# A change to a kernel

A Trainium2 kernel in raw Bass. Each change is traced through the code before it is run; then its result is given, and at the end why.

## The reference

~~~python
import numpy as np
import jax
import jax.numpy as jnp
def _softmax(x, axis=-1):
    return jax.nn.softmax(x, axis=axis)
def _gelu(x):
    return jax.nn.gelu(x, approximate=True)
def _silu(x):
    return jax.nn.silu(x)
def _sigmoid(x):
    return jax.nn.sigmoid(x)
def _layernorm(x, axis=-1, eps=1e-05):
    m = jnp.mean(x, axis=axis, keepdims=True)
    v = jnp.var(x, axis=axis, keepdims=True)
    return (x - m) / jnp.sqrt(v + eps)
def _scatter_add(tgt, idx, src, axis=0):
    return tgt.at[idx].add(src)
def _segment_sum(src, seg, n):
    return jax.ops.segment_sum(src, seg, n)
kernel_name = 'mk_adj_preln_d1_adj_r2_eeea70'
def setup_inputs(seed: int=0):
    np.random.seed(seed)
    _w = jnp.asarray
    def _rec_inputs():
        import jax
        import jax.numpy as jnp
        _gk = jax.random.key(seed)
        x = -0.0005207 + 1.001 * jax.random.normal(jax.random.fold_in(_gk, 1), (4096, 128), jnp.float32)
        _a = jax.random.bernoulli(jax.random.fold_in(_gk, 2), 0.00195312, (4096, 4096))
        adj = _a.astype(jnp.int32)
        return (x, adj)
    x, adj = _rec_inputs()
    def _L0_gnn_setup():
        import jax, jax.numpy as jnp
        import numpy as np
        ALPHA = 0.2
        MASK_VAL = -9000000000000000.0
        key = jax.random.key(seed)
        k1, k2, k3, k4 = jax.random.split(key, 4)
        N, Fin, Fout = (4096, 128, 128)
        h = jax.random.normal(k1, (N, Fin), dtype=jnp.float32)
        adj = jax.random.randint(k2, (N, N), 0, 2, dtype=jnp.int32)
        W = jax.random.normal(k3, (Fin, Fout), dtype=jnp.float32) * 0.06
        a = jax.random.normal(k4, (2 * Fout, 1), dtype=jnp.float32) * 0.06
        return {'h': h, 'adj': adj, 'W': W, 'a': a}
    _L0_gnn_all = _L0_gnn_setup()
    _L0_gnn_in = {k: v for k, v in _L0_gnn_all.items() if k in ('W', 'a')}
    del _L0_gnn_all
    return {'x': x, 'adj': adj, 'L0_gnn_W': _L0_gnn_in['W'], 'L0_gnn_a': _L0_gnn_in['a']}
def reference(x, adj, L0_gnn_W, L0_gnn_a):
    import jax
    import jax.numpy as jnp
    def _L0_gnn_ref(h, adj, W, a):
        import jax, jax.numpy as jnp
        import numpy as np
        ALPHA = 0.2
        MASK_VAL = -9000000000000000.0
        Fout = W.shape[1]
        Wh = h @ W
        a1, a2 = (a[:Fout, 0], a[Fout:, 0])
        e = (Wh @ a1)[:, None] + (Wh @ a2)[None, :]
        e = jnp.where(e > 0, e, ALPHA * e)
        e = jnp.where(adj > 0, e, MASK_VAL)
        attention = jax.nn.softmax(e, axis=1)
        h_prime = attention @ Wh
        return jax.nn.elu(h_prime)
    h = jnp.maximum(_layernorm(x, axis=-1), 0.0)
    x = x + _L0_gnn_ref(h, adj, L0_gnn_W, L0_gnn_a)
    return x
_drawn_inputs = setup_inputs
def setup_inputs(seed=0):
    import zlib
    import numpy as np
    out = dict(_drawn_inputs(seed))
    spreads = {}
    factors = {}
    for name, (base, spread) in spreads.items():
        noise = np.random.default_rng([zlib.crc32(name.encode()), seed]).standard_normal(out[name].shape)
        drawn = base * np.exp(spread * noise) if base else spread * noise
        out[name] = jnp.asarray(drawn.astype(out[name].dtype))
    for name, factor in factors.items():
        out[name] = (out[name] * factor).astype(out[name].dtype)
    return out
~~~

## The kernel

This version passes the check below. Parts that the changes do not touch are left out, as marked.

~~~python
from contextlib import ExitStack
import math
import concourse.bass as bass
from concourse import mybir
ALU = mybir.AluOpType
ACT = mybir.ActivationFunctionType
AX = mybir.AxisListType
F32 = mybir.dt.float32
F16 = mybir.dt.float16
BF16 = mybir.dt.bfloat16
I32 = mybir.dt.int32
U32 = mybir.dt.uint32
U8 = mybir.dt.uint8
P = 128
BT = 4
BLOCK = BT * P
CT = 2 * BT
CHUNK = CT * P
# ... lines 19 to 28 left out
RING = 4
WORDS = 4
PT = 3
def bass_graph_attention(nc: bass.Bass, x: bass.AP, adj: bass.AP, w: bass.AP, a: bass.AP, out: bass.AP):
    N, F = x.shape
    T = N // P
    NB = N // BLOCK
    G = NB // 2
    C = N // CHUNK
    U = NB
    V = F + 1
    W2 = F + 2
    VP = 160
    LO, HI = 0, 1
    BANKS = ((0, 3), (3, 6), (6, 8))
# ... lines 44 to 49 left out
    with ExitStack() as ctx:
# ... lines 51 to 54 left out
        def sem(name):
            return ctx.enter_context(nc.semaphore(name))
        x_sb = sb("x_sb", [P, T, F], F32)
        raw = sb("raw", [P, RING, CT, BLOCK], I32)
        mask = sb("mask", [P, RING, CT, BLOCK], U8)
        words = sb("words", [P, WORDS, CHUNK], F32)
        g_row = sb("g_row", [P, N], F32)
        val = sb("val", [P, T, 2, VP], F16)
        wh_sb = sb("wh_sb", [P, T, W2], F32)
        h_t = sb("h_t", [P, 4, BLOCK], F32)
        hn = sb("hn", [P, 2, BT, F], F32)
        v32 = sb("v32", [P, 2, CT, F], F32)
        num = sb("num", [P, CT, V], F32)
        hp = sb("hp", [P, CT, F], F32)
        neg = sb("neg", [P, CT, F], F32)
        pos = v32[:, 0]
# ... lines 71 to 74 left out
        ident_b = sb("ident_b", [P, P], BF16)
        log_weight = sb("log_weight", [P, 1], F32)
        log_value = sb("log_value", [P, 1], F32)
        step_bias = sb("step_bias", [P, 1], F32)
# ... lines 79 to 91 left out
        rz = sb("rz", [P, CT], F32)
        ones = sb("ones", [P, 1], F32)
        squares = sb("squares", [P, G], F32)
# ... lines 95 to 108 left out
        acc = ps("acc", [P, 4, 512], F32)
        mask_t = ps("mask_t", [P, 2, 2, 512], F32)
        aux = acc[:, 3, :]
# ... lines 112 to 115 left out
        maskt_bytes = mask_t[:].bitcast(U8).rearrange("p s h (i e) -> p s h i e", e=2)
        def acc_tile(t):
            return acc[:, t // PT, (t % PT) * V:(t % PT + 1) * V]
        def acc_bank(k):
            t0, t1 = BANKS[k]
            return acc[:, k, 0:(t1 - t0) * V].rearrange("p (t v) -> p t v", v=V)
        def projected(bank, n):
            return bank[:, 0:n * W2].rearrange("p (t f) -> p t f", f=W2)
# ... lines 124 to 132 stand in the diff
        first_bytes = sem("first_bytes")
        act_bytes = sem("act_bytes")
        turned = sem("turned")
# ... lines 136 to 140 left out
        consts = sem("consts")
# ... lines 142 to 147 left out
        hn_act = sem("hn_act")
# ... lines 149 to 154 left out
        ht_ready = sem("ht_ready")
        wh_ps = sem("wh_ps")
        wh_ready = sem("wh_ready")
        exps_ready = sem("exps_ready")
        word_ready = sem("word_ready")
        v32_first = sem("v32_first")
        v32_ready = sem("v32_ready")
        vh_ready = sem("vh_ready")
        vh_first = sem("vh_first")
        vl_first = sem("vl_first")
        vl_ready = sem("vl_ready")
        z_ready = sem("z_ready")
        spread_ps = sem("spread_ps")
        grow_ready = sem("grow_ready")
        wh_sum = sem("wh_sum")
# ... lines 170 to 175 left out
        ex_ready = sem("ex_ready")
        sum_ready = sem("sum_ready")
        res_ready = sem("res_ready")
# ... lines 179 to 186 stand in the diff
        squares_ready = sem("squares_ready")
        check_ready = sem("check_ready")
        check_ps = sem("check_ps")
# ... lines 190 to 208 left out
        def wait_bank(engine, c, k):
            if k < 2:
                engine.wait_ge(acc_done, 2 * c + k + 1)
            else:
                engine.wait_ge(words_free, U * BT * (c + 1))
        @block.sync
        def _(sp):
            def load_x(b):
# ... lines 217 to 237 stand in the diff
            sp.dma_start(out_v[C - 1, :, 0, 0:3], last[:, 0:3]).then_inc(out_done, 16)
            sp.wait_ge(last_res, 2)
            sp.dma_start(out_v[C - 1, :, 0, 3:4], last[:, 3:4]).then_inc(out_done, 16)
            sp.dma_start(out_v[C - 1, :, 1, 0:2], last[:, 4:6]).then_inc(out_done, 16)
            sp.wait_ge(last_res, 3)
            sp.dma_start(out_v[C - 1, :, 1, 2:4], last[:, 6:8]).then_inc(out_done, 16)
            sp.wait_ge(general_ready, 1)
            with sp.If(sp.value_load(general[0:1, 0:1], min_val=0, max_val=1) > 0):
                sp.wait_ge(out_done, 16 * OUT_DMAS)
                with sp.Fori(0, NB) as b:
                    with sp.Fori(0, BT) as q:
                        sp.wait_ge(gen_res, b * BT + q + 1)
# ... lines 250 to 262 left out
        def _(pool):
# ... lines 264 to 268 left out
            nc.gpsimd.tensor_copy(ident_b[:], ident[:]).then_inc(ident_ready, 1)
            nc.gpsimd.memset(ones[:], 1.0)
            nc.gpsimd.memset(seed_row[:], SEED).then_inc(consts, 1)
            pool.sem_inc(hp_ready, 1)
            def inverse_deviation(i, t0, t1):
                pool.wait_ge(var_ready, i + 1)
                nc.gpsimd.tensor_tensor(half_rstd[:, t0:t1], var4[:, t0:t1], minus_half[:, 0:t1 - t0], ALU.pow).then_inc(rstd_ready, 1)
# ... lines 276 to 282 stand in the diff
            def values(b):
                tt = slice(b * BT, (b + 1) * BT)
                nc.gpsimd.tensor_tensor(v32[:, b % 2, 0:BT], wh_sb[:, tt, 0:F], dv[:, tt].unsqueeze(2).broadcast_to([P, BT, F]), ALU.mult
                                        ).then_inc(v32_ready, 1)
                pool.wait_ge(v32_ready, b)
                nc.gpsimd.tensor_copy(val[:, tt, 0, 0:F], v32[:, b % 2, 0:BT]).then_inc(vh_ready, 1)
                pool.wait_ge(vh_ready, b)
# ... lines 290 to 323 stand in the diff
                                        ).then_inc(hp_ready, 1)
                pool.wait_ge(hp_ready, c + 2)
                pool.nop(nofuse=True)
                nc.gpsimd.tensor_scalar(neg[:], hp[:], 0.0, None, ALU.min).then_inc(neg_ready, 1)
# ... lines 328 to 348 stand in the diff
            act.dma_start(w_sb[:, 0:F], w).then_inc(w_in, 16)
            act.dma_start(a_sb[:], a.rearrange("(k o) e -> k (o e)", k=2)).then_inc(w_in, 16)
            act.wait_ge(consts, 6)
            nc.scalar.activation(warm[:], warm[:], ACT.Exp).then_inc(warm_ready, 1)
            def centre(b):
                act.wait_ge(mean_in, b + 1 if b < 2 else b // 2 + 2)
                if b >= 2:
                    act.wait_ge(ht_ps, b - 1)
                for q in range(2) if b >= 2 else range(2, BT):
                    t = b * BT + q
                    last = nc.scalar.activation(hn[:, b % 2, q], x_sb[:, t], ACT.Identity, scale=-2.0, bias=twice[:, t:t + 1])
                last.then_inc(hn_act, 1)
            def rectify(b):
# ... lines 362 to 364 left out
                nc.scalar.activation(h_t[:, b % 4], turned_bank(b), ACT.Relu, scale=-1.0).then_inc(ht_ready, 1)
            def exponentials(g0, g1):
                act.wait_ge(wh_ready, 3 * g1)
                tt = slice(g0 * CT, g1 * CT)
                f1, f2 = (wh_sb[:, tt, F + u] for u in range(2))
                for row, f, scale, bias in ((gq[:, 0, tt], f1, -B, log_weight), (gq[:, 1, tt], f2, B, log_weight),
                                            (dv[:, tt], f2, ALPHA, log_value)):
                    nc.scalar.activation(row, f, ACT.Exp, scale=scale, bias=bias[:, 0:1]).then_inc(exps_ready, 1)
            def first_high_values():
                act.wait_ge(v32_first, 1)
                nc.scalar.copy(val[:, 0:BT, 0, 0:F], v32[:, 0, 0:BT]).then_inc(vh_first, 1)
            def to_bytes(c, u, k):
                n = c * U + u
# ... lines 378 to 393 stand in the diff
            act.wait_ge(wt_ps, 1)
            nc.scalar.copy(wa_t[:], aux[:, 0:W2]).then_inc(wt_ready, 1)
            rectify(0)
# ... lines 397 to 440 stand in the diff
                nc.scalar.activation(neg[:], neg[:], ACT.Exp).then_inc(ex_ready, 1)
            def store(c):
                act.wait_ge(res_ready, c + 1)
                act.dma_start(out_v[c].rearrange("p b q f -> p b (q f)"),
                              x_sb[:, group(c)].rearrange("p (b q) f -> p b (q f)", b=2)).then_inc(out_done, 16)
            for c in range(1, C):
# ... lines 447 to 452 stand in the diff
                        to_bytes(c, u, k)
                store(c - 1)
            nc.scalar.activation(warm[:], warm[:], ACT.Exp).then_inc(warm_ready, 1)
# ... lines 456 to 462 stand in the diff
                for t in range(t0, t1):
                    last = nc.scalar.activation(neg[:, t], num[:, t, 0:F], ACT.Exp, scale=rz[:, t:t + 1])
                last.then_inc(last_ex, 1)
            act.wait_ge(general_ready, 1)
            with act.If(act.value_load(general[0:1, 0:1], min_val=0, max_val=1) > 0):
                act.sem_inc(gen_row, 1)
                with act.Fori(0, T) as t:
                    act.wait_ge(gen_spread, t + 1)
                    nc.scalar.copy(f2_row[:, bass.ds(t * P, P)], acc[:, 1, 0:P]).then_inc(gen_row, 1)
# ... lines 472 to 478 left out
        def _(dve):
            links = [0]
            def link(ins):
                links[0] += 1
                ins.then_inc(dve_chain, 1)
# ... lines 484 to 490 stand in the diff
                dve.wait_ge(x_in[b], 16)
# ... lines 492 to 500 stand in the diff
                nc.vector.scalar_tensor_tensor(var4[:, tt], spread_sq[:, tt], 4.0 / F, apart[:, tt], ALU.mult, ALU.add
                                               ).then_inc(var_ready, 1)
            def centre(b):
                dve.wait_ge(mean_in, b + 1)
                for q in range(2):
                    t = b * BT + q
                    last = nc.vector.tensor_scalar(hn[:, b % 2, q], x_sb[:, t], -2.0, twice[:, t:t + 1], ALU.mult, ALU.add)
                last.then_inc(hn_dve, 1)
            def keep_projected(g, k):
                t0, t1 = BANKS[k]
                tt = slice(g * CT + t0, g * CT + t1)
                dve.wait_ge(wh_ps, 3 * g + k + 1)
                dve.wait_ge(rstd_ready, g + 2 if g else 1 + (t1 > BT))
                nc.vector.tensor_tensor(wh_sb[:, tt], projected(projected_bank(g, k), t1 - t0),
                                        half_rstd[:, tt].unsqueeze(2).broadcast_to([P, t1 - t0, W2]), ALU.mult).then_inc(wh_ready, 1)
            def make_words(g0, g1, exps):
                tt = slice(g0 * CT, g1 * CT)
                dve.wait_ge(exps_ready, exps - 1)
                link(nc.vector.tensor_scalar(gq_hi[:, :, tt].bitcast(U32), gq[:, :, tt].bitcast(U32), 0xFFFFE000, None,
                                             ALU.bitwise_and))
                nc.vector.tensor_copy(gq_word_h[:, :, tt, HI], gq_hi[:, :, tt]).then_inc(word_ready, 1)
                nc.vector.tensor_tensor(gq_word_h[:, :, tt, LO], gq[:, :, tt], gq_hi[:, :, tt], ALU.subtract).then_inc(word_ready, 1)
            def split_weights_sums(g0, g1, exps):
                tt = slice(g0 * CT, g1 * CT)
                dve.wait_ge(exps_ready, exps)
                link(nc.vector.tensor_copy(val[:, tt, 0, F], dv[:, tt]))
                nc.vector.tensor_tensor(val[:, tt, 1, F], dv[:, tt], val[:, tt, 0, F], ALU.subtract).then_inc(z_ready, 1)
            def first_values():
# ... lines 529 to 537 stand in the diff
                    if q == 0:
                        dve.wait_ge(turned, n + 1)
                if n >= 1:
                    dve.wait_ge(words_free, 4 * n + q - WORDS + 1)
                t = u * BT + q
                nc.vector.scalar_tensor_tensor(words[:, q], g_row[:, c * CHUNK:(c + 1) * CHUNK], gq_word[:, 1, t:t + 1],
                                               maskt_bytes[:, u % 2, q // 2, :, q % 2], ALU.max, ALU.mult).then_inc(words_ready, 1)
            def take_sums(c):
                dve.wait_ge(hp_ready, c + 1)
                for k, (t0, t1) in enumerate(BANKS):
                    wait_bank(dve, c, k)
                    nc.vector.tensor_tensor(num[:, t0:t1], acc_bank(k), seed_row[:].unsqueeze(1).broadcast_to([P, t1 - t0, V]), ALU.add
                                            ).then_inc(acc_free, 1)
                dve.wait_ge(acc_free, 3 * c + 3)
                nc.vector.reciprocal(rz[:], num[:, :, F]).then_inc(rz_ready, 1)
            def result(c):
                dve.wait_ge(ex_ready, c + 1)
                dve.wait_ge(sum_ready, c + 1)
                nc.vector.scalar_tensor_tensor(x_sb[:, group(c)], neg[:], -1.0, hp[:], ALU.add, ALU.add
# ... lines 557 to 605 stand in the diff
            dve.wait_ge(mean_ready, 1)
            for c in range(1, C):
                dve.wait_ge(grow_ready, 2 * c + 2)
                for u in range(U):
                    for q in range(BT):
                        weights(c, u, q)
# ... lines 612 to 615 left out
            dve.wait_ge(squares_ready, G)
# ... lines 617 to 622 left out
            nc.vector.tensor_reduce(check[:, 1:2], squares[:], AX.X, ALU.add).then_inc(check_ready, 1)
            last = (C - 1) * CT
            def last_result(k):
                t0, t1 = BANKS[k]
                dve.wait_ge(last_ex, k + 1)
                nc.vector.scalar_tensor_tensor(x_sb[:, last + t0:last + t1], neg[:, t0:t1], 1.0, hp[:, t0:t1], ALU.min, ALU.add
                                               ).then_inc(last_res, 1)
            dve.wait_ge(less_one, 1)
            for k, (t0, t1) in enumerate(BANKS):
                dve.wait_ge(acc_done, 2 * (C - 1) + k + 1)
                link(nc.vector.tensor_tensor(num[:, t0:t1], acc_bank(k), seed_row[:].unsqueeze(1).broadcast_to([P, t1 - t0, V]), ALU.add))
                nc.vector.reciprocal(rz[:, t0:t1], num[:, t0:t1, F]).then_inc(last_rz, 1)
            dve.wait_ge(last_rz, 3)
# ... lines 636 to 644 stand in the diff
            nc.vector.tensor_scalar(outside[:, 0:1], aux[0:1, 0:1], P * (W + G) - 0.5, None, ALU.is_lt)
            link(nc.vector.tensor_scalar(outside[:, 1:2], aux[0:1, 1:2], N * F * VALUE_RMS ** 2, None, ALU.is_lt))
            link(nc.vector.tensor_tensor(general[:], outside[:, 0:1], outside[:, 1:2], ALU.max))
# ... lines 648 to 650 left out
            with dve.If(dve.value_load(general[0:1, 0:1], min_val=0, max_val=1) > 0):
# ... lines 652 to 654 left out
                with dve.Fori(0, T) as t:
# ... lines 656 to 684 left out
                    nc.vector.scalar_tensor_tensor(res_tile, neg_tile, -1.0, pos_tile, ALU.add, ALU.add).then_inc(gen_res, 1)
        @block.tensor
        def _(pe):
            pe.wait_ge(ident_ready, 3)
            pe.wait_ge(consts, 6)
            def turn_x(b):
                if b < 2:
# ... lines 692 to 713 stand in the diff
                    last = nc.tensor.matmul(bank[:, t - t0], h_t[:, (2 * g + t // BT) % 4, (t % BT) * P:(t % BT + 1) * P], w_sb[:],
# ... lines 715 to 732 stand in the diff
                    for t in range(CT):
                        last = nc.tensor.transpose(maskt_pairs[:, u % 2, h, t * P:(t + 1) * P], mask_pairs[:, u % RING, t, :, h], ident_b[:])
                last.then_inc(turned, 1)
            def product(c, u, q):
                n = c * U + u
                first = (u, q) == (0, 0)
                pe.wait_ge(words_ready, 4 * n + q + 1)
                tile = u * BT + q
# ... lines 741 to 747 stand in the diff
                    low = words_h[:, q, t * P:(t + 1) * P, LO]
                    nc.tensor.matmul(acc_tile(t), high, val[:, tile, 0, 0:V], start=first and t % PT == 0, stop=False, skip_group_check=True)
                    nc.tensor.matmul(acc_tile(t), high, val[:, tile, 1, 0:V], start=False, stop=False, skip_group_check=True)
                    last = nc.tensor.matmul(acc_tile(t), low, val[:, tile, 0, 0:V], start=False, stop=False, skip_group_check=True)
                    if (u, q) == (U - 1, BT - 1) and t in (2, 5):
                        last.then_inc(acc_done, 1)
                last.then_inc(words_free, 1)
            def last_product():
                product(C - 1, U - 1, 0)
                for t in range(CT):
                    for q in range(1, BT):
                        if t == 0:
                            pe.wait_ge(words_ready, BT * (C * U - 1) + q + 1)
                        tile = (U - 1) * BT + q
                        high = words_h[:, q, t * P:(t + 1) * P, HI]
                        low = words_h[:, q, t * P:(t + 1) * P, LO]
                        nc.tensor.matmul(acc_tile(t), high, val[:, tile, 0, 0:V], start=False, stop=False, skip_group_check=True)
                        nc.tensor.matmul(acc_tile(t), high, val[:, tile, 1, 0:V], start=False, stop=False, skip_group_check=True)
# ... lines 766 to 833 stand in the diff
                    if (c, u) == (C - 1, U - 1):
                        last_product()
                    else:
# ... lines 837 to 842 stand in the diff
            pe.wait_ge(general_ready, 1)
            with pe.If(pe.value_load(general[0:1, 0:1], min_val=0, max_val=1) > 0):
                for t in range(T):
                    pe.wait_ge(gen_row, t + 1)
                    nc.tensor.transpose(acc[:, 1, 0:P], wh_sb[:, t, F + 1:W2].broadcast_to([P, P]), ident[:]).then_inc(gen_spread, 1)
                pe.wait_ge(gen_row, T + 1)
                with pe.Fori(0, T) as t:
                    pe.wait_ge(gen_exp, t + 1)
                    for half in range(2):
                        pe.wait_ge(gen_copied, 2 * t + half + 1)
                        for i in range(T // 2):
                            j = half * T // 2 + i
                            last = nc.tensor.transpose(acc[:, i // 4, (i % 4) * P:(i % 4 + 1) * P], score[:, j * P:(j + 1) * P], ident[:])
# ... lines 856 to 858 left out
                    for j in range(T):
                        last = nc.tensor.matmul(mask_t[:, 1, 1, 0:F], weights_t[:, j], wh_sb[:, j, 0:F], start=(j == 0), stop=(j == T - 1))
# ... lines 861 to 881 left out
~~~

## The check

Each version is built for the chip and then run in the instruction-level simulator with its race detector on. The run must end, and the outputs must be finite and agree with the reference within bounds. A version can fail by a data race, a semaphore race, a deadlock, NaN or inf, wrong values, a read of memory that it has not written, or a refusal by the build. The simulator fills memory that was never written with NaN and refuses most reads of bytes that still belong to an earlier tile. The race detector takes semaphore waits and drains, with what follows from them, as order. Queue order serves between TensorE's matmuls and transposes, except in the row-tile case below; on another engine it does not order a compute instruction's write after an earlier compute instruction's read, whatever the distance. It also counts as data races, when nothing orders them, two engines on one PSUM bank and 32-partition quadrant, reads included; two matmuls from different row tiles of one tiling mode into one bank and quadrant; and two Pool instructions in which different Q7 cores both read or both write the same 16 partitions, the cores being counted from each operand's start partition. A wait on an engine's compute instruction covers its earlier compute instructions. Most reads of SBUF or PSUM bytes last written under another tensor's name are refused, padding included.

## Change 1, to the kernel above

~~~diff
--- before.py
+++ after.py
@@ -124,9 +124,11 @@
         def group(g):
             return slice(g * CT, (g + 1) * CT)
         def turned_bank(b):
-            return mask_t[:, 1, b % 2, :] if b < 6 else aux
+            return mask_t[:, 1, b % 2, :] if b < 4 else aux
         def projected_bank(g, k):
-            return acc[:, k, :] if g < 3 else aux
+            if g == 0:
+                return acc[:, k, :]
+            return mask_t[:, 1, k - 1, :] if g == 1 and k >= 1 else aux
         x_in = [sem(f"x_in{b}") for b in range(NB)]
         w_in = sem("w_in")
         raw_in = [[sem(f"raw_in{s}_{k}") for k in range(2)] for s in range(RING)]
@@ -179,8 +181,6 @@
         less_one = sem("less_one")
         last_rz = sem("last_rz")
         last_pos = sem("last_pos")
-        pool_pos = sem("pool_pos")
-        last_sum = sem("last_sum")
         last_ex = sem("last_ex")
         last_res = sem("last_res")
         out_done = sem("out_done")
@@ -217,21 +217,15 @@
                 sp.dma_start(x_sb[:, b * BT:(b + 1) * BT, :], x_v[b]).then_inc(x_in[b], 16)
             def load_raw(n, k):
                 sp.dma_start(raw[:, n % RING, k * BT:(k + 1) * BT], adj_v[n // U, k, n % U]).then_inc(raw_in[n % RING][k], 16)
-            for b in range(4):
-                load_x(b)
-            for k in range(2):
-                load_raw(0, k)
-            for b in range(4, 6):
-                load_x(b)
-            for n in range(1, C * U):
-                if n == 2:
-                    for b in range(6, NB):
-                        load_x(b)
+            for n in range(C * U):
+                if n < G:
+                    load_x(2 * n)
+                    load_x(2 * n + 1)
                 for k in range(2):
-                    if n == RING:
-                        sp.wait_ge(first_bytes, k + 1)
-                    elif n > RING:
-                        sp.wait_ge(act_bytes, 2 * (n - RING) + k - 1)
+                    if (n, k) == (RING, 0):
+                        sp.wait_ge(first_bytes, 1)
+                    elif n >= RING:
+                        sp.wait_ge(act_bytes, 2 * (n - RING) + k)
                     load_raw(n, k)
             last = x_sb[:, (C - 1) * CT:C * CT]
             sp.wait_ge(last_res, 1)
@@ -276,7 +270,7 @@
             def centre(b):
                 pool.wait_ge(mean_in, b // 2 + 2)
                 pool.wait_ge(ht_ps, b - 1)
-                for q in range(2 if b < 6 else 0, BT):
+                for q in range(2, BT):
                     t = b * BT + q
                     last = nc.gpsimd.tensor_scalar(hn[:, b % 2, q], x_sb[:, t], -2.0, twice[:, t:t + 1], ALU.mult, ALU.add)
                 last.then_inc(hn_pool, 1)
@@ -290,34 +284,35 @@
                 nc.gpsimd.tensor_tensor(val[:, tt, 1, 0:F], v32[:, b % 2, 0:BT], val[:, tt, 0, 0:F], ALU.subtract).then_inc(vl_ready, 1)
             inverse_deviation(0, 0, BT)
             inverse_deviation(1, BT, CT)
-            for g in (1, 2):
-                centre(2 * g)
-                centre(2 * g + 1)
-                inverse_deviation(g + 1, g * CT, (g + 1) * CT)
-                if g == 1:
-                    pool.wait_ge(z_ready, 1)
-                    pool.wait_ge(first_bytes, 2)
-                    values(1)
+            pool.wait_ge(vh_first, 1)
+            nc.gpsimd.tensor_tensor(val[:, 0:BT, 1, 0:F], v32[:, 0, 0:BT], val[:, 0:BT, 0, 0:F], ALU.subtract).then_inc(vl_first, 1)
+            centre(2)
+            centre(3)
+            inverse_deviation(2, CT, 2 * CT)
+            values(1)
             pool.wait_ge(z_ready, 2)
             values(2)
             values(3)
+            centre(4)
+            centre(5)
+            inverse_deviation(3, 2 * CT, 3 * CT)
             centre(6)
             centre(7)
             inverse_deviation(4, 3 * CT, 4 * CT)
+            pool.wait_ge(z_ready, 3)
             values(4)
             values(5)
-            pool.wait_ge(z_ready, 3)
+            nc.gpsimd.tensor_tensor(hp[:], wh_sb[:, group(0), 0:F], wh_sb[:, group(1), 0:F], ALU.add).then_inc(wh_sum, 1)
+            pool.wait_ge(wh_sum, 1)
+            nc.gpsimd.tensor_tensor(hp[:], hp[:], wh_sb[:, group(2), 0:F], ALU.add).then_inc(wh_sum, 1)
+            pool.wait_ge(z_ready, 4)
             values(6)
             values(7)
-            pool.wait_ge(vl_ready, NB - 1)
-            total = v32[:, 0]
-            nc.gpsimd.tensor_tensor(total, wh_sb[:, group(0), 0:F], wh_sb[:, group(1), 0:F], ALU.add).then_inc(wh_sum, 1)
-            for g in range(2, G):
-                pool.wait_ge(wh_sum, g - 1)
-                nc.gpsimd.tensor_tensor(total, total, wh_sb[:, group(g), 0:F], ALU.add).then_inc(wh_sum, 1)
+            pool.wait_ge(wh_sum, 2)
+            nc.gpsimd.tensor_tensor(hp[:], hp[:], wh_sb[:, group(3), 0:F], ALU.add).then_inc(wh_sum, 1)
             for i, n in enumerate((4, 2, 1)):
                 pool.wait_ge(wh_sum, G - 1 + i)
-                nc.gpsimd.tensor_tensor(total[:, 0:n], total[:, 0:n], total[:, n:2 * n], ALU.add).then_inc(wh_sum, 1)
+                nc.gpsimd.tensor_tensor(hp[:, 0:n], hp[:, 0:n], hp[:, n:2 * n], ALU.add).then_inc(wh_sum, 1)
             def tail(c):
                 pool.wait_ge(rz_ready, c + 1)
                 nc.gpsimd.tensor_tensor(hp[:], num[:, :, 0:F], rz[:].unsqueeze(2).broadcast_to([P, CT, F]), ALU.mult
@@ -328,21 +323,9 @@
                 pool.wait_ge(pos_ready, c + 1)
                 nc.gpsimd.tensor_tensor(hp[:], hp[:], x_sb[:, group(c)], ALU.add).then_inc(sum_ready, 1)
                 pool.wait_ge(res_ready, c + 1)
-            pool.wait_ge(squares_ready, G)
             for c in range(C - 1):
                 tail(c)
             nc.gpsimd.tensor_scalar(hp[:], x_sb[:, (C - 1) * CT:C * CT], -1.0, None, ALU.add).then_inc(less_one, 1)
-            pool.wait_ge(less_one, 1)
-            for k, (t0, t1) in enumerate(BANKS[0:2]):
-                if k == 0:
-                    pool.wait_ge(last_rz, 1)
-                    for t in range(t0, t1):
-                        last = nc.gpsimd.tensor_scalar(pos[:, t], num[:, t, 0:F], rz[:, t:t + 1], 0.0, ALU.mult, ALU.max)
-                    last.then_inc(pool_pos, 1)
-                    pool.wait_ge(pool_pos, 1)
-                else:
-                    pool.wait_ge(last_pos, 1)
-                nc.gpsimd.tensor_tensor(hp[:, t0:t1], hp[:, t0:t1], pos[:, t0:t1], ALU.add).then_inc(last_sum, 1)
             pool.drain().then_inc(pool_done, 1)
         @block.scalar
         def _(act):
@@ -378,16 +361,18 @@
                 act.wait_ge(raw_in[u % RING][k], (2 * c + u // RING + 1) * 16)
                 if n >= RING:
                     act.wait_ge(turned, n - RING + 1)
-                nc.scalar.activation(mask[:, u % RING, k * BT:(k + 1) * BT], raw[:, u % RING, k * BT:(k + 1) * BT], ACT.Sigmoid,
-                                     scale=64.0, bias=step_bias[:, 0:1]).then_inc(act_bytes, 1)
+                nc.scalar.activation(mask[:, u % RING, k * BT:(k + 1) * BT], raw[:, u % RING, k * BT:(k + 1) * BT], ACT.Sign,
+                                     bias=step_bias[:, 0:1]).then_inc(act_bytes, 1)
             def row_copy(g, k):
                 act.wait_ge(spread_ps, 2 * g + k + 1)
-                nc.scalar.copy(g_row[:, g * CHUNK + k * 512:g * CHUNK + (k + 1) * 512], mask_t[:, 0, k, :] if g == 0 else aux
+                nc.scalar.copy(g_row[:, g * CHUNK + k * 512:g * CHUNK + (k + 1) * 512], acc[:, k, :] if g == 0 else aux
                                ).then_inc(grow_ready, 1)
             def square(g):
-                if g >= 1:
+                if g == 0:
+                    act.wait_ge(vl_ready, NB - 1)
+                else:
                     act.wait_ge(squares_ready, g)
-                nc.scalar.activation(neg[:], val[:, group(g), 0, 0:F], ACT.Square, accum_out=squares[:, g:g + 1]
+                nc.scalar.activation(v32[:, 1], val[:, group(g), 0, 0:F], ACT.Square, accum_out=squares[:, g:g + 1]
                                      ).then_inc(squares_ready, 1)
             centre(0)
             centre(1)
@@ -397,44 +382,43 @@
             act.wait_ge(wa_ps, 1)
             nc.scalar.copy(w_sb[:, F:W2], aux[:, F:W2]).then_inc(wa_ready, 1)
             rectify(1)
+            to_bytes(0, 0, 1)
+            exponentials(0, 1)
+            first_high_values()
+            row_copy(0, 0)
+            row_copy(0, 1)
             centre(2)
             centre(3)
-            exponentials(0, 1)
+            to_bytes(0, 1, 0)
             rectify(2)
             rectify(3)
-            row_copy(0, 0)
-            row_copy(0, 1)
-            first_high_values()
-            to_bytes(0, 1, 0)
+            to_bytes(0, 1, 1)
+            exponentials(1, 2)
+            to_bytes(0, 2, 0)
             centre(4)
             centre(5)
+            to_bytes(0, 2, 1)
             rectify(4)
             rectify(5)
-            to_bytes(0, 1, 1)
-            exponentials(1, G - 1)
-            for u in (2, 3):
-                for k in range(2):
-                    to_bytes(0, u, k)
+            to_bytes(0, 3, 0)
+            centre(6)
+            to_bytes(0, 3, 1)
+            exponentials(2, 3)
+            centre(7)
             to_bytes(0, 4, 0)
             rectify(6)
             to_bytes(0, 4, 1)
             rectify(7)
-            for u in (5, 6):
+            to_bytes(0, 5, 0)
+            to_bytes(0, 5, 1)
+            exponentials(3, 4)
+            for u in (6, 7):
                 for k in range(2):
                     to_bytes(0, u, k)
-            exponentials(G - 1, G)
-            for k in range(2):
-                to_bytes(0, 7, k)
-            for g in (1, 2):
-                for k in range(2):
-                    row_copy(g, k)
+                    if u == 6:
+                        row_copy(1, k)
             for k in range(2):
                 to_bytes(1, 0, k)
-            for k in range(2):
-                row_copy(3, k)
-            act.wait_ge(vh_ready, NB - 1)
-            for g in range(G):
-                square(g)
             def tail(c):
                 act.wait_ge(neg_ready, c + 1)
                 nc.scalar.activation(hp[:], hp[:], ACT.Relu).then_inc(pos_ready, 1)
@@ -447,6 +431,10 @@
                 for u in range(1 if c == 1 else 0, 6):
                     for k in range(2):
                         to_bytes(c, u, k)
+                    if c < C - 1 and u in (3, 4):
+                        row_copy(c + 1, u - 3)
+                    if c == 2 and u < G:
+                        square(u)
                 tail(c - 1)
                 for u in range(6, U):
                     for k in range(2):
@@ -456,7 +444,7 @@
             act.drain().then_inc(act_done, 1)
             for k, (t0, t1) in enumerate(BANKS):
                 act.wait_ge(last_rz, k + 1)
-                if k == 1:
+                if k < 2:
                     for t in range(t0, t1):
                         last = nc.scalar.activation(pos[:, t], num[:, t, 0:F], ACT.Relu, scale=rz[:, t:t + 1])
                     last.then_inc(last_pos, 1)
@@ -484,7 +472,7 @@
                 dve.wait_ge(dve_chain, links[0])
             nc.vector.memset(log_weight[:], LOG_WEIGHT).then_inc(consts, 1)
             nc.vector.memset(log_value[:], LOG_VALUE).then_inc(consts, 1)
-            nc.vector.memset(step_bias[:], -32.0).then_inc(consts, 1)
+            nc.vector.memset(step_bias[:], -0.5).then_inc(consts, 1)
             nc.vector.memset(warm[:], 0.0).then_inc(consts, 1)
             nc.vector.memset(minus_half[:], -0.5).then_inc(consts, 1)
             def row_halves(b):
@@ -492,9 +480,11 @@
                 for t in range(b * BT, (b + 1) * BT):
                     last = nc.vector.bn_stats(stats[:, t, :], x_sb[:, t, :])
                 return last
-            def moments(i, t0, t1):
+            def means(i, t0, t1):
                 tt = slice(t0, t1)
                 nc.vector.tensor_tensor(twice[:, tt], stats[:, tt, 1], stats[:, tt, 4], ALU.add).then_inc(mean_in, 1)
+            def variances(i, t0, t1):
+                tt = slice(t0, t1)
                 link(nc.vector.tensor_tensor(apart[:, tt], stats[:, tt, 1], stats[:, tt, 4], ALU.subtract))
                 nc.vector.scalar_tensor_tensor(spread_sq[:, tt], stats[:, tt, 2], F * EPS, stats[:, tt, 5], ALU.add, ALU.add)
                 link(nc.vector.tensor_tensor(apart[:, tt], apart[:, tt], apart[:, tt], ALU.mult))
@@ -529,9 +519,6 @@
                 dve.wait_ge(exps_ready, 3)
                 nc.vector.tensor_tensor(v32[:, 0, 0:BT], wh_sb[:, 0:BT, 0:F], dv[:, 0:BT].unsqueeze(2).broadcast_to([P, BT, F]), ALU.mult
                                         ).then_inc(v32_first, 1)
-            def first_low_values():
-                dve.wait_ge(vh_first, 1)
-                nc.vector.tensor_tensor(val[:, 0:BT, 1, 0:F], v32[:, 0, 0:BT], val[:, 0:BT, 0, 0:F], ALU.subtract).then_inc(vl_first, 1)
             def weights(c, u, q):
                 n = c * U + u
                 if q % 2 == 0:
@@ -557,49 +544,53 @@
                                                ).then_inc(res_ready, 1)
             for b in range(2):
                 link(row_halves(b))
-                moments(b, b * BT, (b + 1) * BT)
+                means(b, b * BT, (b + 1) * BT)
+                variances(b, b * BT, (b + 1) * BT)
                 centre(b)
+            dve.wait_ge(raw_in[0][0], 16)
+            nc.vector.tensor_scalar(mask[:, 0, 0:BT], raw[:, 0, 0:BT], 0, None, ALU.is_gt).then_inc(first_bytes, 1)
+            for k in range(3):
+                keep_projected(0, k)
+            make_words(0, 1, 3)
+            first_values()
+            split_weights_sums(0, 1, 3)
             row_halves(2)
             link(row_halves(3))
-            moments(2, CT, 2 * CT)
-            for k in range(3):
-                keep_projected(0, k)
-            for k in range(2):
-                dve.wait_ge(raw_in[0][k], 16)
-                nc.vector.tensor_scalar(mask[:, 0, k * BT:(k + 1) * BT], raw[:, 0, k * BT:(k + 1) * BT], 0, None, ALU.is_gt
-                                        ).then_inc(first_bytes, 1)
-                if k == 0:
-                    make_words(0, 1, 3)
-            first_values()
-            split_weights_sums(0, 1, 3)
-            row_halves(4)
-            link(row_halves(5))
-            moments(3, 2 * CT, 3 * CT)
-            first_low_values()
-            for k in range(3):
-                keep_projected(1, k)
+            means(2, CT, 2 * CT)
             dve.wait_ge(grow_ready, 2)
-            weights(0, 0, 0)
-            for k in range(3):
-                keep_projected(2, k)
-            for w in range(1, U * BT):
+            for w in range(U * BT):
                 u, q = w // BT, w % BT
                 weights(0, u, q)
+                if w == 0:
+                    variances(2, CT, 2 * CT)
+                if w == 3:
+                    for k in range(3):
+                        keep_projected(1, k)
+                    row_halves(4)
+                    link(row_halves(5))
+                    means(3, 2 * CT, 3 * CT)
                 if w == 4:
-                    make_words(1, G - 1, 6)
-                    split_weights_sums(1, G - 1, 6)
-                    dve.wait_ge(word_ready, 4)
-                if w in (5, 7):
-                    last = row_halves(6 + (w - 5) // 2)
-                if w == 7:
-                    link(last)
-                    moments(4, 3 * CT, 4 * CT)
-                if w in (16, 18, 20):
-                    keep_projected(3, (w - 16) // 2)
-                if w == 23:
-                    make_words(G - 1, G, 9)
-                    split_weights_sums(G - 1, G, 9)
-                    dve.wait_ge(word_ready, 6)
+                    variances(3, 2 * CT, 3 * CT)
+                if w == 5:
+                    make_words(1, 2, 6)
+                    split_weights_sums(1, 2, 6)
+                if w == 8:
+                    row_halves(6)
+                if w == 9:
+                    link(row_halves(7))
+                    means(4, 3 * CT, 4 * CT)
+                    variances(4, 3 * CT, 4 * CT)
+                if w in (10, 11, 12):
+                    keep_projected(2, w - 10)
+                if w == 13:
+                    make_words(2, 3, 9)
+                    split_weights_sums(2, 3, 9)
+                if w in (17, 18, 19):
+                    keep_projected(3, w - 17)
+                if w == 21:
+                    make_words(3, 4, 12)
+                    split_weights_sums(3, 4, 12)
+                    dve.wait_ge(word_ready, 2 * G)
             dve.wait_ge(mean_ps, 1)
             dve.wait_ge(consts, 6)
             nc.vector.tensor_scalar(seed_row[:, 0:F], aux[:, 0:F], SEED / N, None, ALU.mult).then_inc(mean_ready, 1)
@@ -636,9 +627,10 @@
             for t in range(t0, t1):
                 ins = nc.vector.tensor_scalar(pos[:, t], num[:, t, 0:F], rz[:, t:t + 1], 0.0, ALU.mult, ALU.max)
             link(ins)
-            link(nc.vector.tensor_tensor(hp[:, t0:t1], hp[:, t0:t1], pos[:, t0:t1], ALU.add))
-            for k in range(2):
-                dve.wait_ge(last_sum, k + 1)
+            nc.vector.tensor_tensor(hp[:, t0:t1], hp[:, t0:t1], pos[:, t0:t1], ALU.add)
+            for k, (t0, t1) in enumerate(BANKS[0:2]):
+                dve.wait_ge(last_pos, k + 1)
+                link(nc.vector.tensor_tensor(hp[:, t0:t1], hp[:, t0:t1], pos[:, t0:t1], ALU.add))
                 last_result(k)
             last_result(2)
             dve.wait_ge(check_ps, 1)
@@ -692,22 +684,20 @@
                     pe.wait_ge(hn_dve, b + 1)
                 else:
                     pe.wait_ge(hn_pool, b - 1)
-                if b < 6:
-                    pe.wait_ge(hn_act, b + 1)
+                pe.wait_ge(hn_act, b + 1)
                 if b >= 2:
-                    pe.wait_ge(ht_ready, b - 1 if b < 6 else b)
+                    pe.wait_ge(ht_ready, b - 1 if b < 4 else b)
+                if b == 4:
+                    pe.wait_ge(wh_ready, 4)
+                if b == 6:
+                    pe.wait_ge(wh_ready, 9)
                 for q in range(BT):
                     last = nc.tensor.transpose(turned_bank(b)[:, q * P:(q + 1) * P], hn[:, b % 2, q], ident[:])
                 last.then_inc(ht_ps, 1)
             def project(g, k):
                 t0, t1 = BANKS[k]
-                if g == 3 and k == 0:
-                    pe.wait_ge(ht_ready, NB)
-                else:
-                    pe.wait_ge(ht_ready, 2 * g + 1 + (t1 > BT))
-                if g in (1, 2):
-                    pe.wait_ge(wh_ready, 3 * (g - 1) + k + 1)
-                if g == 3 and k >= 1:
+                pe.wait_ge(ht_ready, 2 * g + 1 + (t1 > BT or g >= 2))
+                if g >= 2 and k >= 1:
                     pe.wait_ge(wh_ready, 3 * g + k)
                 bank = projected(projected_bank(g, k), PT)
                 for t in range(t0, t1):
@@ -715,18 +705,23 @@
                                             start=True, stop=True)
                 last.then_inc(wh_ps, 1)
             def spread_words(g, k):
-                pe.wait_ge(word_ready, (2, 4, 4, 6)[g])
-                bank = mask_t[:, 0, k, :] if g == 0 else aux
+                pe.wait_ge(word_ready, 2 * g + 2)
+                bank = acc[:, k, :] if g == 0 else aux
+                if g == 1 and k == 0:
+                    pe.wait_ge(wh_ready, 3 * G)
+                elif g >= 1:
+                    pe.wait_ge(grow_ready, 2 * g + k)
                 for q in range(BT):
                     t = g * CT + k * BT + q
                     last = nc.tensor.transpose(bank[:, q * P:(q + 1) * P], gq_word[:, 0, t:t + 1].broadcast_to([P, P]), ident[:])
                 last.then_inc(spread_ps, 1)
             def turn(c, u):
                 n = c * U + u
-                if n:
-                    pe.wait_ge(act_bytes, 2 * n)
-                else:
-                    pe.wait_ge(first_bytes, 2)
+                pe.wait_ge(act_bytes, 2 * n + 1)
+                if n == 0:
+                    pe.wait_ge(first_bytes, 1)
+                if n == 1:
+                    pe.wait_ge(wh_ready, 6)
                 if n >= 2:
                     pe.wait_ge(words_ready, 4 * (n - 1))
                 for h in range(2):
@@ -741,7 +736,7 @@
                 for t in range(CT):
                     if first and t % PT == 0:
                         if c == 0:
-                            pe.wait_ge(wh_ready, 3 * (G - 2) + t // PT + 1)
+                            pe.wait_ge(grow_ready, 2)
                         else:
                             pe.wait_ge(acc_free, 3 * (c - 1) + t // PT + 1)
                     high = words_h[:, q, t * P:(t + 1) * P, HI]
@@ -766,68 +761,60 @@
                         last = nc.tensor.matmul(acc_tile(t), low, val[:, tile, 0, 0:V], start=False, stop=False, skip_group_check=True)
                     if t in (2, 5, 7):
                         last.then_inc(acc_done, 1)
-            def keep_awake(n):
+            def keep_awake(n, bank):
                 for _ in range(n):
-                    nc.tensor.matmul(mask_t[:, 0, 0, :], ident_b[:], ident_b[:].unsqueeze(1).broadcast_to([P, BT, P]), start=True, stop=True)
-            keep_awake(8)
+                    nc.tensor.matmul(bank, ident_b[:], ident_b[:].unsqueeze(1).broadcast_to([P, BT, P]), start=True, stop=True)
+            keep_awake(8, mask_t[:, 0, 0, :])
             turn_x(0)
             pe.wait_ge(w_in, 32)
             nc.tensor.transpose(aux[:, 0:F], w_sb[:, 0:F], ident[:])
             nc.tensor.transpose(aux[:, F:W2], a_sb[:], ident[0:2, 0:2]).then_inc(wt_ps, 1)
-            keep_awake(2)
+            keep_awake(2, mask_t[:, 0, 0, :])
             pe.wait_ge(wt_ready, 1)
             nc.tensor.matmul(aux[:, F:W2], wa_t[:, 0:F], wa_t[:, F:W2], start=True, stop=True).then_inc(wa_ps, 1)
             turn_x(1)
             pe.wait_ge(wa_ready, 1)
             for k in range(3):
                 project(0, k)
-            keep_awake(4)
-            turn_x(2)
-            turn_x(3)
-            keep_awake(2)
+            keep_awake(3, mask_t[:, 0, 0, :])
+            turn(0, 0)
             spread_words(0, 0)
             spread_words(0, 1)
-            for k in range(3):
-                project(1, k)
-            pe.wait_ge(grow_ready, 2)
-            turn(0, 0)
-            turn_x(4)
-            turn_x(5)
-            for k in range(3):
-                project(2, k)
+            keep_awake(6, aux)
             for u in range(U):
                 if u % 2 == 0:
-                    pe.wait_ge(z_ready, (0, 2, 2, 3)[u // 2] or 1)
+                    pe.wait_ge(z_ready, u // 2 + 1)
                 if u == 0:
                     pe.wait_ge(vl_first, 1)
                 else:
                     pe.wait_ge(vl_ready, u)
-                if u >= U // 2:
+                if u == U - 1:
                     turn(0, u + 1)
                 for q in range(BT):
                     product(0, u, q)
                     w = u * BT + q
-                    if q == 1 and u < U // 2:
-                        if u == 0:
-                            pe.wait_ge(ht_ready, 6)
+                    if w == 0:
+                        turn_x(2)
+                        turn_x(3)
+                    if w == 1:
+                        for k in range(3):
+                            project(1, k)
+                    if q == (2 if u == 0 else 1) and u < U - 1:
                         turn(0, u + 1)
-                    if w == 9:
-                        turn_x(6)
-                    if w == 11:
-                        turn_x(7)
-                    if w in (13, 15, 17):
-                        project(3, (w - 13) // 2)
-                    if w in (19, 20, 21, 22, 25, 27):
-                        i = (19, 20, 21, 22, 25, 27).index(w)
-                        if i == 0:
-                            pe.wait_ge(wh_ready, 3 * G)
-                        else:
-                            pe.wait_ge(grow_ready, 2 + i)
-                        spread_words(1 + i // 2, i % 2)
-                    if w == 29:
-                        pe.wait_ge(grow_ready, 2 * G)
+                    if w in (6, 7):
+                        turn_x(w - 2)
+                    if w in (8, 10, 11):
+                        project(2, (8, 10, 11).index(w))
+                    if w in (12, 14):
+                        turn_x(6 + (w - 12) // 2)
+                    if w in (16, 17, 18):
+                        project(3, w - 16)
+                    if w in (22, 24):
+                        spread_words(1, (w - 22) // 2)
+                    if w == 30:
+                        pe.wait_ge(grow_ready, 4)
                         pe.wait_ge(wh_sum, G + 2)
-                        nc.tensor.matmul(aux[:, 0:F], ones[:].broadcast_to([P, P]), v32[:, 0, 0], start=True, stop=True
+                        nc.tensor.matmul(aux[:, 0:F], ones[:].broadcast_to([P, P]), hp[:, 0], start=True, stop=True
                                          ).then_inc(mean_ps, 1)
             for c in range(1, C):
                 for u in range(U):
@@ -837,6 +824,8 @@
                         turn(c, u + 1)
                         for q in range(BT):
                             product(c, u, q)
+                            if c < C - 1 and u in (3, 4) and q == 1:
+                                spread_words(c + 1, u - 3)
             pe.wait_ge(check_ready, 1)
             pe.wait_ge(mean_ready, 1)
             nc.tensor.matmul(aux[0:1, 0:2], ones[:], check[:], start=True, stop=True).then_inc(check_ps, 1)
~~~

### Trace

1. Hunks in order.
- `turned_bank`: blocks 4..7 now use aux (acc bank 3). `projected_bank`: g=0 uses acc 0..2; g=1 uses aux, then mask_t[1,0] and mask_t[1,1]; g≥2 uses aux.
- Semaphores `pool_pos` and `last_sum` are removed.
- SP: x and raw loads are interleaved, with new waits on `first_bytes`/`act_bytes`.
- Pool: `centre` always covers q 2..3, low values of block 0 move here, the order changes, and the column total moves to `hp`. The Pool part of the last tail is removed.
- Act: Sign replaces Sigmoid, `square` writes v32[:,1], and byte and row-copy orders change.
- DVE: `step_bias` is -0.5, `moments` is split, and weights are interleaved with projection.
- PE: waits, banks and order change.

2. Byte counts. `first_bytes` now gets one increment, for mask[:,0,0:4]. Act issues to_bytes(0,0,1) first, giving act_bytes=1. (n,k) for n≥1 then gives 2n+k+... : after to_bytes(n,k) the count is 2n+k. `turn(n)` needs (n,1) complete, which is 2n+1 by the count 1 for (0,1), 2 for (1,0), 3 for (1,1). That matches `2 * n + 1` under count = 2n+k. SP reload of (n,k) frees (n-4,k): count 2(n-4)+k, as written. For (4,0), `first_bytes` 1; for (4,1), act_bytes 1. Correct.

3. Sign output into U8. Sign(0-0.5) = -1 and Sign(1-0.5) = +1. Is -1 written to a uint8 as 0? The old form gave sigmoid(-32)≈0 and sigmoid(32)=1, both representable. A saturating fp32→uint8 conversion gives 0; a wrapping one gives 255. The Trainium skill does not say. The DVE half of n=0 uses is_gt, which gives 0/1. The deliberate -0.5 bias fits saturation at 0. The printed lines leave this open.

4. hn and centre counts. Does Act `centre(b)` cover q 0,1 and Pool 2,3 for b≥2? Act uses `range(2) if b >= 2`, and Pool uses q 2..3. All four are covered. `mean_in` after blocks 0,1 is 2; group 1 makes 3, and b=2 needs 2//2+2=3. b=4 needs 4 and b=6 needs 5. Reuse of hn[b%2] waits `ht_ps` b-1, which covers turn_x(b-2). `turn_x(b)` waits hn_pool b-1; for b=2 that is 1. These hold.

5. aux users in PE order: wt/wa, then project(0,*) in acc 0..2, turn(0,0), spread_words(0) in acc 0,1, and keep_awake(6, aux). Does aux keep_awake race with Act's read of aux[:,F:W2]? `wa_ready` was waited by PE. spread(0) overwrites acc 0 after word_ready 2. Does word_ready 2 imply keep_projected(0,k)? make_words comes later on DVE, and a wait on an engine's compute instruction covers its earlier compute instructions. It also guards acc 1. Product (0,0) starts each bank after `grow_ready` 2; acc 2 read by keep_projected(0,2) is covered through word_ready.

6. mask_t[1,*]. turn_x(2) goes to mask_t[1,0] and turn_x(3) to mask_t[1,1], after turned_bank(0),(1); ht_ready b-1 = 1, 2 covers them. project(1,0) in aux at w=1: ht_ready 3 needed, and t1=3 gives 2+1+0=3. project(1,1) in mask_t[1,0]: ht_ready 4, so both rectifies have read. project(1,2) in mask_t[1,1] likewise. Then turn(0,1) after product q=2 writes mask_t[1,*]: n==1 waits wh_ready 6. DVE does keep_projected(1) after weights w=3. Does weights w=3 require anything from PE after that wait? Weights(0,0,q) needs turned 1 and words_free 4n+q-3 only for n≥1. No cycle: w=0..3 need nothing further. keep_projected(1) waits wh_ps 6, rstd_ready 3. Pool inverse_deviation(2) waits var_ready 3, which DVE issues after weight 0. Good.

7. Pool order. `vh_first` comes from Act's first_high_values, which waits v32_first, issued by DVE early. PE needs `vl_first` before product (0,0); Pool gives it before centre(2). centre(2) waits mean_in 3 and ht_ps 1. Pool `values(1)` precedes z_ready 2; `vl_ready` 1 is needed at u=1. values(1) reads wh_sb block 1 and dv of group 0; inverse_deviation(2) before it waits var_ready 3, which is later than first_values and z. v32[:,1] is fresh. values(2) writes v32[:,0] read by Act first_high (vh_first waited) and by Pool's own vl_first; Pool WAR needs a wait: `pool.wait_ge(v32_ready, b)` follows the first write. For values(1), the v32_ready wait 1 and vh_ready 1 cover its own earlier ones, so vl_first is covered. v32[:,1] in values(3) writes over values(1)'s, read by its vl_ready instruction; values(2)'s waits on v32_ready 2 cover it.

8. `exponentials(1,2)` on Act waits wh_ready 6; before it are to_bytes(0,1,*), rectify(2),(3). centre(4) on Act waits mean_in 4, issued on DVE at w=3. Act's exponentials(1,2) precedes it. DVE w=4 weights waits turned 2: turn(0,1) waits act_bytes 3, ready before exponentials. DVE w=5 make_words waits exps_ready 5 and Act needs wh_ready 6. Good.

9. PE w=6: turn_x(4) waits ht_ready 4, wh_ready 4 (aux read of project(1,0)), hn_pool 3. Pool centre(4) comes after values(3), which needs z_ready 2 (DVE w=5). PE at w=5 before it runs turn(0,2), needing act_bytes 5; to_bytes(0,2,1) follows centre(4),(5) on Act. centre(5) waits ht_ps 4: turn_x(3) done. Centre(4) on Act needs ht_ps 3. Fine. DVE w=6,7 need words_free 3,4 and turned 2. PE w=6 turn_x(4), w=7 turn_x(5) waits ht_ready 5: Act rectify(4) waits ht_ps 5. b=4 <-> `b - 1 if b < 4 else b`: turn_x(5) needs 5. Both share aux, good. Product(0,1) needs vl_ready 1.

10. PE w=8: u=2 waits z_ready 2, vl_ready 2. project(2,0) needs ht_ready 6 after w=8; DVE w=8 waits turned 3, from turn(0,2) at w=5. project(2,1) at w=10 waits wh_ready 7. DVE keep_projected(2,0) comes after weights w=10: needs words_free 7. PE at w=10 product needs words_ready 11, satisfied. After w=9, PE turn(0,3) needs act_bytes 7: Act to_bytes(0,3,1) follows centre(6), needing mean_in 5 (DVE w=9) and ht_ps 5. DVE w=9 needs words_free 6. Good. keep_projected(2) needs rstd 4: Pool inverse(3) after centre(5), needing var_ready 4 at w=4. project(2,2) at w=11 waits wh_ready 8: DVE keep_projected(2,1) after weights 11, needing words_free 8. Good. w=12: DVE weights 12 needs turned 4 (w=9) and words_free 9; then keep (2,2) → 9. PE w=12 turn_x(6) waits wh_ready 9, hn_pool 5, ht_ready 6. Pool centre(6) waits mean_in 5. Good.

11. Act exponentials(2,3) waits wh_ready 9 after to_bytes(0,3,1); PE turn(0,4) at w=13 needs act_bytes 9, from to_bytes(0,4,1), behind centre(7) and rectify(6). centre(7) needs ht_ps 6; rectify(6) ht_ps 7 at w=12. Good. DVE make_words(2,3) after w=13 waits exps 8; weights 13 need words_free 10. w=14 turn_x(7) waits ht_ready 7 and hn_pool 6: available. project(3) at w=16..18: product(0,4,0) waits z_ready 3, vl_ready 4: values(4) waits z_ready 3 and is later on Pool; its value is issued after centre(7), inverse(4). vl_ready 4 is values(4). project(3,0) waits ht_ready 8; rectify(7) follows to_bytes(0,4,1), which needs raw and turned 1. DVE w=17: needs words_free 14. project(3,1) at w=17 waits wh_ready 10, DVE after weights 17. Good. PE w=17 turn(0,5) needs act_bytes 11, before exponentials(3,4). w=21 turn(0,6) needs act_bytes 13; exponentials(3,4) waits wh_ready 12, DVE w=19. Fine. DVE make_words(3) at w=21 waits exps 11, 12.

12. w=22 spread_words(1,0): word_ready 4, wh_ready 12. w=24: u=6 waits z_ready 4, vl_ready 6; Pool hp sums read wh groups 0..2 after z_ready 3 (wh_ready 9 implied). Group 3 after z_ready 4. spread(1,1) waits grow_ready 3; Act row_copy(1,0) follows to_bytes(0,6,0). turn(0,7) at w=25 needs to_bytes(0,7,1), behind row_copy(1,1), which needs spread_ps 4 at w=24. Good. Mean at w=30: hp[:,0] after wh_sum 6. Counts 1,2,3 then waits 3,4,5 for n=4,2,1. Right. turn(0,8)=turn at u=7 needs act_bytes 17: to_bytes(1,0,*) available.

13. Chunk 2/3 rows. At c=1, Act row_copy(2,0) after u=3, waits spread_ps 5; PE gives it at (1,3) q=1, needing grow_ready 4, and aux read by seed_row (mean_ready). Does PE wait for mean_ready before overwriting aux? spread_words(2,0) only waits word_ready and grow_ready. But product(1,0,0) waits words_ready 33; DVE's weights(1,...) follow seed_row, so ordered. For c=2, spread(3) is guarded by grow_ready 6,7. DVE waits grow_ready 2c+2. Act tail(0) comes after u=5. Good. to_bytes(1,4) is behind row_copy(2,0). PE turn(1,4) precedes product (1,3) in the loop, `turn(c, u + 1)` first, then products q with spread at q==1. turn(1,4) waits act_bytes 2*12+1=25, that is to_bytes(1,4,1). Act must pass row_copy(2,0), placed after to_bytes(1,3,1), and it waits spread_ps 5, which PE issues only after turn(1,4). A cycle.

14. Check of step 13. Act order at c=1: to_bytes(1,3,0), to_bytes(1,3,1), row_copy(2,0), to_bytes(1,4,0). spread_ps after chunk 0 is 4: spread(0) gives 2 and w=22,24 give 2. row_copy(2,0) waits 2*2+0+1=5. act_bytes after to_bytes(1,3,1) is 2*11+1=23. PE turn(1,4): n=12 at u+1=4, so it belongs to loop u=3, ahead of product (1,3,*). It waits 25. Does Act's n lead PE's? c=1 has U=8, so n=8+4=12 is exact. No other spread_ps source precedes: (1,3) q==1 is the first. So Act holds at 5 and PE holds at 25. The printed `turn(c, u + 1)` stands before `for q`.

15. Is `turn(c, u + 1)` with u=3 perhaps n=11, because c=1's u=0 is turned at the end of chunk 0? At (0,7) turn(0,8) is n=8, that is (1,0). At (1,0) turn(1,1) is n=9; at (1,3) n=12. Confirmed: the cycle stands.

16. Forecast: the tail edits (Act Relu for k<2, DVE adds after last_pos) have their waits, and Sign into U8 is uncertain. The certain fault on every schedule is the cycle between Act's `row_copy(2,0)` and PE's `turn(1,4)`, so a hang is expected unless an earlier refusal intervenes.

Verdict before the run: it deadlocks (chance of passing: 6 in 100).

### Result

The version deadlocked.

~~~text
DeadlockException: Deadlock detected!
simulate(): machine quiescent with 7 timeline(s) still parked — deadlock:
  Core 0: ACT waits for PE, PE waits for ACT.
  The program has branches, so an instruction said to be still to come may never run.
  Core 0: ACT is stuck at I-487 (TensorCopy, kernel.py:368): spread_ps (Sem151) is 2 and must be >= 3. PE I-2237 (Matmult, kernel.py:716) would add 1, but comes 45 instructions after I-2190, where PE is stuck; 5 more instructions would add to it.
  Core 0: PE is stuck at I-2190 (EventSemaphore, just before kernel.py:729): act_bytes (Sem118) is 12 and must be >= 13. ACT I-490 (Activation, kernel.py:364) would add 1, but comes 2 instructions after I-487, where ACT is stuck; 50 more instructions would add to it.
  Core 0: DVE is stuck at I-959 (EventSemaphore, just before kernel.py:530): turned (Sem119) is 6 and must be >= 7. PE I-2206 (Matmult, kernel.py:729) would add 1, but comes 16 instructions after I-2190, where PE is stuck; 25 more instructions would add to it.
  Core 0: PL is stuck at I-350 (TensorTensor, kernel.py:318): rz_ready (Sem156) is 0 and must be >= 1. DVE I-996 (Reciprocal, kernel.py:539) would add 1, but comes 21 instructions after I-959, where DVE is stuck; 2 more instructions would add to it.
  Core 0: SP is stuck at I-95 (DMACopy, kernel.py:219): act_bytes (Sem118) is 12 and must be >= 13. ACT I-490 (Activation, kernel.py:364) would add 1, but comes 2 instructions after I-487, where ACT is stuck; 50 more instructions would add to it.
~~~

## Trying a fix

ACT stops in `row_copy(1, 0)`: `spread_ps` is 2, needs 3. PE stops in `turn(0, 6)`: `act_bytes` is 12, needs 2*6+1 = 13. ACT issues `to_bytes(0, 6, 0)` (count 12), then that row copy; `to_bytes(0, 6, 1)` stands behind it. PE turns block 6 at w = 21, and `spread_words(1, 0)` follows at w = 22. The new `if u == 6:` sets this off. Both bytes of block 6 must precede the first copy; moving the copies to u = 7 gives that, and the second spread at w = 24 precedes `turn(0, 7)`. The same slip stands in chunks 1 and 2, as steps 13 to 15 found for `row_copy(2, 0)`: there each PE spread moves one block earlier, leaving the ACT order alone.

~~~diff
--- before.py
+++ after.py
@@ -416,5 +416,5 @@
                 for k in range(2):
                     to_bytes(0, u, k)
-                    if u == 6:
+                    if u == 7:
                         row_copy(1, k)
             for k in range(2):
@@ -825,6 +825,6 @@
                         for q in range(BT):
                             product(c, u, q)
-                            if c < C - 1 and u in (3, 4) and q == 1:
-                                spread_words(c + 1, u - 3)
+                            if c < C - 1 and u in (2, 3) and q == 1:
+                                spread_words(c + 1, u - 2)
             pe.wait_ge(check_ready, 1)
             pe.wait_ge(mean_ready, 1)
~~~

`turn(0, 6)` gets count 13 before any row copy. In later chunks the spread after `turn(c, 3)` needs only bytes already issued before its copy, and the one after `turn(c, 4)` likewise. Waits on `grow_ready` still guard `aux`, and the new order asks less of DVE. The risk left is what the deadlock hid: -1 from Sign written to an unsigned byte, which must become 0, and the left-out placement of `result`. Chance of passing: 77 in 100.

The patched version passed the check.

The run confirms the patch as a whole; neither edit was run alone, and it was not run on a chip. It cures the order and keeps the change, though chunk 1's row copies come one block later. "Waits on `grow_ready` still guard `aux`" omits the read for `seed_row`, which `words_ready` orders. The remark on `result` rested on left-out lines.

## Why change 1 failed

The deciding rule is that an engine reaches its waits in program order: the Trainium skill's PSUM page gives ScalarE a strict FIFO and keeps MATMULs in program order. Before the change, `row_copy(1, k)` stood after the last `to_bytes(0, 7, k)`, so no byte conversion of chunk 0 lay behind it. A chip would hang too, since the waits cannot be met; the skill's hang page lists an unsatisfiable set of semaphore waits as a cause.

The trace in hindsight. The outcome was foreseen by a wrong cause. Steps 13 to 16 blame `row_copy(2,0)` against `turn(1,4)`, but the run stopped in chunk 0. That later cycle is real by the code (23 reached, 25 needed) but was not reached; the second edit of the patched version removes it.

Step 11 finds that `turn(0, 6)` needs `act_bytes` 13, looks only at the wait of `exponentials(3, 4)`, and ends with "Fine": only 11 is reached before `exponentials(3, 4)`, and the thirteenth increment also stands behind `row_copy(1, 0)`, whose spread comes at w=22, after w=21.

Step 12, "turn(0,7) at w=25": it tests the next turn, while PE is already stuck before w=22.

Step 14, "spread_ps after chunk 0 is 4": it stays at 2, and chunk 0 never ends.

Step 3's doubt about Sign into U8 is settled for the simulator by the patched version, which keeps it; for the chip it stays open.

To carry over. When an instruction that waits on another engine, such as a row copy, is placed ahead of one that the other engine waits for, such as a byte conversion, write down, for every such placement, the semaphore value reached before it and the value the other engine demands before it issues the awaited work. Do this for chunk 0 as well as for later chunks.
